# A change to a kernel

A Trainium2 kernel in raw Bass. Each change is traced through the code before it is run; then its result is given, and at the end why.

## The inputs

From the reference program:

~~~python
kernel_name = 'mk_gnn_resnorm_d2_gnn_r8_069c86'
~~~

The reference program's inputs, by name, type and shape:

~~~text
x: float32 [1250, 512]
src: int32 [21250]
dst: int32 [21250]
L0_gnn_W: float32 [512, 512]
L0_gnn_a: float32 [1024, 1]
L0_gnn_base_w: float32 [512, 512]
L0_gnn_spline_w: float32 [512, 512, 8]
L1_gnn_W1: float32 [512, 512]
L1_gnn_b1: float32 [512]
L1_gnn_W2: float32 [512, 512]
L1_gnn_b2: float32 [512]
L1_gnn_gamma: float32 [512]
L1_gnn_beta: float32 [512]
~~~

## The kernel

This version passes the check below. Parts that the changes do not touch are left out, as marked.

~~~python
import concourse.bass as bass
from concourse import mybir
from contextlib import ExitStack
F32 = mybir.dt.float32
R32 = mybir.dt.float32r
F16 = mybir.dt.float16
U16 = mybir.dt.uint16
I32 = mybir.dt.int32
ALU = mybir.AluOpType
ACT = mybir.ActivationFunctionType
AX = mybir.AxisListType
N = 1250
F = 512
P = 125
J = N // P
FT = F // 128
E = 21250
KC = E // P
CPB = KC // J
SLACK = 2
NB = 6
CH = 3
W = 418
NP = CH * W
EROWS = 85
EH = KC // EROWS
NS = 8
GRID_STEP = 2.0 / 5
GRID_0 = -3 * GRID_STEP - 1.0
SLOPE = 0.2
ABSENT = 1e30
EPS = 1e-5
HALF = J // 2
HW = HALF * P
STEPS = FT * (NS + 1)
IOTA = N + 2 * P
def at_least(eng, sem, value):
    if isinstance(value, int) and value <= 0:
        return
    eng.wait_ge(sem, value)
class CountingSemaphores:
    def __init__(self, sem, kind):
        self.onehot_ready = sem(kind + "_onehot_ready")
        self.chunks_summed = sem(kind + "_chunks_summed")
        self.block_taken = sem(kind + "_block_taken")
        self.staged = sem(kind + "_staged")
        self.turned = sem(kind + "_turned")
        self.turn_taken = sem(kind + "_turn_taken")
        self.masked = sem(kind + "_masked")
        self.max_ready = sem(kind + "_max_ready")
def pipeline(steps, *parts):
    for slot in range(-max(lead for lead, _ in parts), steps):
        for lead, part in parts:
            if 0 <= slot + lead < steps:
                part(slot + lead)
def gnn_kernel(nc, x, src, dst, W0, a0, base_w, spline_w, W1, b1, W2, b2, gamma, beta, out):
    ctx = ExitStack()
    with ctx:
        def keep(name, shape, dt):
            return ctx.enter_context(nc.sbuf_tensor(name, shape, dt))
        def region(name, size, *lives):
            made = []
            for life in lives:
                with ExitStack() as stack:
                    made += [stack.enter_context(nc.sbuf_tensor(*t)) for t in life]
            keep(name, [128, size // 4], F32)
            return made
        def sem(name):
            return ctx.enter_context(nc.semaphore(name))
        x_f = keep("x_f", [P, J, F], F32)
# ... lines 71 to 84 left out
        cols = keep("cols", [128, 4, FT], F32)
# ... lines 86 to 91 left out
        (e_i, e_f, a_row, dga, crc) = region(
            "place_0", 25088,
            [("e_i", [EROWS, 2, EH * P], I32), ("e_f", [EROWS, 2, EH * P], F32),
             ("a_row", [1, 2 * F], F32), ("dga", [128, 2, FT, 128], F32)],
            [("crc", [P, J, NP], U16)])
# ... lines 97 to 105 left out
        (ct, vb, ab, bb, sb_, w12, a1) = region(
            "place_2", 25088,
            [("ct", [P, J, NP], U16)],
            [("vb", [128, 2, HW], F32), ("ab", [128, 3, HW], F32), ("bb", [128, 2, HW], F32),
             ("sb_", [128, 3, HW], F32)],
            [("w12", [128, 2, FT, F], F32), ("a1", [128, FT, W], F32)])
        (pen, tm, t_b, wk, ph, pl, wh, wl, bh, bl, a1h, a1l, ch, ch2, cl) = region(
            "place_3", 20096,
            [("pen", [P, J, P], F32), ("tm", [P, J, P], F32), ("t_b", [P, NP], F32)],
            [("wk", [P, 5, W], F32), ("ph", [P, 2, W], R32), ("pl", [P, 2, W], R32)],
            [("wh", [128, 2, F], R32), ("wl", [128, 2, F], R32),
             ("bh", [128, 2, HW], R32), ("bl", [128, 2, HW], R32)],
            [("a1h", [128, FT, W], R32), ("a1l", [128, FT, W], R32),
             ("ch", [P, 2, W], R32), ("ch2", [P, W], R32), ("cl", [P, W], R32)])
        (s_b, zm_b, m_b, u_b, cb, hh, hl) = region(
            "place_4", 15072,
            [("s_b", [P, NP], F32), ("zm_b", [P, NP], F32), ("m_b", [P, NP], F32)],
            [("u_b", [128, 2, HW], F32), ("cb", [128, 3, HW], F32)],
            [("hh", [128, FT, W], R32), ("hl", [128, FT, W], R32)])
        (xh, xl, raw2, base2, raw3, base3, x1h, x1l) = region(
            "place_5", 40960,
            [("xh", [P, J, F], R32), ("xl", [P, J, F], R32)],
            [("raw2", [128, FT, 1024], F32), ("base2", [128, FT, 128], F32),
             ("raw3", [128, FT, 1024], F32), ("base3", [128, FT, 128], F32)],
            [("x1h", [P, J, F], R32), ("x1l", [P, J, F], R32)])
        (junk, wab, dgn, lob, hib, viol, agg, zt) = region(
            "place_6", 20096,
            [("junk", [128, 2, F], F32), ("wab", [P, 2, F], F32), ("dgn", [P, J, P], F32),
             ("lob", [P, KC + 18], F32), ("hib", [P, KC + 18], F32), ("viol", [P, KC + 2], F32)],
            [("agg", [128, FT, NP], F32)],
            [("zt", [128, FT, NP], F32)])
        raws = [raw0, raw1, raw2, raw3]
        bases = [base0, base1, base2, base3]
        ps = ctx.enter_context(nc.psum_tensor("ps", [128, 8, 512], F32))
        edges_in = sem("edges_in"); x_in = sem("x_in"); w_in = sem("w_in"); a_in = sem("a_in")
# ... lines 141 to 159 left out
        w_turned = sem("w_turned"); w_hi = sem("w_hi"); w_lo = sem("w_lo"); step_used = sem("step_used")
        added = sem("added"); ln_stat = sem("ln_stat"); ln_var = sem("ln_var"); ln_std = sem("ln_std")
        ln_rstd = sem("ln_rstd"); x1_ready = sem("x1_ready")
        x1_hi = sem("x1_hi"); x1_lo = sem("x1_lo"); mlp_hi = sem("mlp_hi"); mlp_lo = sem("mlp_lo")
        c_hi = sem("c_hi"); wide_hi = sem("wide_hi"); wide_lo = sem("wide_lo"); wide_used = sem("wide_used"); c_used = sem("c_used");
        h_hi = sem("h_hi"); h_lo = sem("h_lo"); m1_sum = sem("m1_sum"); a1_ready = sem("a1_ready")
# ... lines 166 to 170 left out
        PSW = [(3 * par, 3 * par + 3) for par in range(2)]
        def wide(par):
            return ps[0:P, PSW[par][0]:PSW[par][1], 0:W]
        def rows(t):
            return t.rearrange("p (c w) -> p c w", w=W)
        ROUNDS = ((0, 4), (4, 8), (8, J))
        TURN_AT = ((8, 10), (12, 14))
        def turn_block(pe, sems, b, r0, rounds, apart=1):
            at_least(pe, sems.staged, b + 1)
            for r in rounds:
                lo, hi = ROUNDS[r]
                bank = 6 + (r0 + r) % 2
                at_least(pe, sems.turn_taken, 3 * b + r - apart)
                for n, rt in enumerate(range(lo, hi)):
                    last = pe.transpose(ps[0:P, bank, n * P:(n + 1) * P], stage[:, rt * P:(rt + 1) * P],
                                        ident[0:P, 0:P])
                last.then_inc(sems.turned, 1)
        def take_block(act, sems, b, summed, par):
            at_least(act, sems.chunks_summed, summed)
            at_least(act, sems.turned, 3 * b)
            act.activation(rows(stage[:, :]), wide(par), ACT.Copy).then_inc(sems.staged, 1)
            act.activation(ct[:, bass.ds(b, 1), :].rearrange("p o (c w) -> p (o c) w", w=W), wide(par),
                           ACT.Copy).then_inc(sems.block_taken, 1)
        def take_turned(act, sems, b, r0):
            if isinstance(b, int) and b == 0:
                act.wait_ge(crc_padded, 1)
            for r, (lo, hi) in enumerate(ROUNDS):
                bank = 6 + (r0 + r) % 2
                at_least(act, sems.turned, 3 * b + r + 1)
                bankv = ps[0:P, bank, 0:(hi - lo) * P].rearrange("p (n c) -> p n c", c=P)
                act.activation(crc[:, lo:hi, bass.ds(b * P, P)], bankv, ACT.Copy)
                if r == 0:
                    at_least(act, sems.masked, b)
                act.activation(pen[:, lo:hi, :], bankv, ACT.Relu, bias=absent[0:P, :],
                               scale=-ABSENT).then_inc(sems.turn_taken, 1)
        def mask_block(pool, sems, b):
            at_least(pool, sems.turn_taken, 3 * (b + 1))
            at_least(pool, sems.max_ready, b)
            mask_tiles(pool, b, 0, J).then_inc(sems.masked, 1)
        def mask_tiles(eng, b, lo, hi):
            trow = t_b[:, bass.ds(b * P, P)].rearrange("p (o c) -> p o c", o=1).broadcast_to([P, hi - lo, P])
            return eng.tensor_tensor(tm[:, lo:hi, :], trow, pen[:, lo:hi, :], ALU.subtract)
        def max_block(dve, sems, b):
            at_least(dve, sems.masked, b + 1)
            dve.tensor_reduce(mxb[:, :, bass.ds(b, 1)], tm[:, :, :], AX.X, ALU.max).then_inc(sems.max_ready, 1)
        def chunk_free(b, m):
            if m >= NB:
                return CPB * b + m - NB + 3
            if isinstance(b, int) and b == 0:
                return (0, 0, 0, 0, 1, 2)[m]
            before = (12, 13, 14, 15, 16, 11)[m]
            return CPB * (b - 1) + before + 3
        def each_pair(eng, body):
            body(0, True, False)
            with eng.Fori(1, J // 2 - 1) as i:
                body(i, False, False)
            body(J // 2 - 1, False, True)
        ROW_BANKS = ((6, 7, 6), (0, 1, 2))
        LAST_BANKS = (6, 7, 0)
        LARGEST_BANKS = (1, 2, 5)
        SHARED = (9, 16)
        FIRST_SLOT = 4
        SUMMED = KC + SLACK
        def shared_count(b, m):
            return len(SHARED) * (b - 2) + SHARED.index(m) + 1
        def widths(c):
            return min(W, N - c * W)
        def chunk(c):
            return slice(c * W, (c + 1) * W)
        def diagonal(dve, diag, col, p, tiles):
            eye = ident[0:p, 0:p].rearrange("p (o c) -> p o c", o=1).broadcast_to([p, tiles, p])
            val = col.rearrange("p (t o) -> p t o", o=1).broadcast_to([p, tiles, p])
            return dve.tensor_tensor(diag, eye, val, ALU.mult)
        def layer_stats(dve, ready, stat, var, h):
            for j in range(h * HALF, (h + 1) * HALF):
                dve.wait_ge(ready, j + 1)
                dve.bn_stats(stats[:, j, :], x_f[:, j, :]).then_inc(stat, 1)
            for j in range(h * HALF, (h + 1) * HALF):
                dve.wait_ge(stat, j + 1)
                dve.bn_aggr(mv[:, j, :], stats[:, j, :]).then_inc(var, 1)
        def layer_std(act, var, std, h):
            act.wait_ge(var, (h + 1) * HALF)
            act.activation(rstd[:, h * HALF:(h + 1) * HALF], mv[:, h * HALF:(h + 1) * HALF, 1], ACT.Sqrt,
                           bias=eps[0:P, :]).then_inc(std, 1)
        def layer_scale(dve, std, step, ready, h):
            half = slice(h * HALF, (h + 1) * HALF)
            dve.wait_ge(std, h + 1)
            dve.reciprocal(rstd[:, half], rstd[:, half]).then_inc(step, 1)
            dve.wait_ge(step, h + 1)
            for j in range(h * HALF, (h + 1) * HALF):
                dve.tensor_scalar(x_f[:, j, :], x_f[:, j, :], mv[:, j, 0:1], rstd[:, j:j + 1],
                                  ALU.subtract, ALU.mult).then_inc(ready, 1)
        def skip_first(part):
            return lambda q: part(q) if q else None
        def spline(q):
            return q - q // (NS + 1) - 1
        def is_silu(q):
            return q % (NS + 1) == 0
        def each_block(eng, body):
            body(0)
            with eng.Fori(1, J - 1) as b:
                body(b)
        block = ctx.enter_context(nc.Block())
        @block.sync
        def _(sp):
# ... lines 276 to 278 left out
            sp.dma_start(w_st[:, :, :], W0.rearrange("(t p) o -> p t o", p=128)).then_inc(w_in, 16)
            sp.dma_start(x_f[:, :, :], x.rearrange("(j p) f -> p j f", p=P)).then_inc(x_in, 16)
            for i, v in enumerate((b1, b2, gamma, beta)):
                sp.dma_start(cols[:, i, :], v.rearrange("(t p) -> p t", p=128),
# ... lines 283 to 286 left out
            def load_raw(it):
                sp.dma_start(raws[it][:, :, :], sw[:, :, it * 1024:(it + 1) * 1024]).then_inc(raw_in[it], 16)
                sp.dma_start(bases[it][:, :, :], bw[:, :, it * 128:(it + 1) * 128]).then_inc(raw_in[it], 16)
# ... lines 290 to 294 left out
            load_raw(3)
            sp.wait_ge(basis_lo, 2 * STEPS)
            for i, v in enumerate((W1, W2)):
                sp.dma_start(w12[:, i, :, :], v.rearrange("(t p) o -> p t o", p=128)).then_inc(w12_in, 16)
            ov = out.rearrange("(j p) f -> p j f", p=P)
            for h in range(2):
                sp.wait_ge(out_ready, (h + 1) * HALF)
                sp.dma_start(ov[:, h * HALF:(h + 1) * HALF, :],
                             x_f[:, h * HALF:(h + 1) * HALF, :]).then_inc(stored, 16)
            sp.wait_ge(stored, 32)
        @block.gpsimd
        def _(pool):
# ... lines 307 to 326 left out
            def node_product(i, j, slot):
                at_least(pool, st_ready, (1 - i) * J + j - 1)
                pool.tensor_tensor(junk[0:P, slot:slot + 1, :], x_f[:, bass.ds(j, 1), :],
                                   wab[:, i:i + 1, :], ALU.mult).then_inc(product, 1)
# ... lines 331 to 335 left out
            pool.wait_ge(wa_wide, 1)
            pool.memset(crc[:, :, N:], 0).then_inc(crc_padded, 1)
            def pair(i, first, last):
                for par in range(2):
# ... lines 340 to 349 left out
                    pool.tensor_tensor(xl[:, bass.ds(b, 1), :], x_f[:, bass.ds(b, 1), :],
                                       xh[:, bass.ds(b, 1), :].bitcast(F32), ALU.subtract).then_inc(x_lo_ready, 1)
            each_pair(pool, pair)
            pool.wait_ge(flag_ready, 1)
# ... lines 354 to 357 left out
            def low_part(q):
                pool.wait_ge(p_hi, q + 1)
                at_least(pool, p_used, q - 1)
                pool.tensor_tensor(pl[:, q % 2, :], wk[:, q % 5, :], ph[:, q % 2, :].bitcast(F32),
                                   ALU.subtract).then_inc(p_lo, 1)
            pipeline(CH * J, (1, low_part))
            def basis_sum(q):
                if not is_silu(q):
                    pool.wait_ge(cubed, spline(q) + 1)
                    pool.tensor_tensor(sb_[:, q % 3, :], sb_[:, q % 3, :], bb[:, spline(q) % 2, :],
                                       ALU.add).then_inc(basis, 1)
            def basis_low(q):
                pool.wait_ge(basis_hi, q + 1)
                at_least(pool, step_used, q - 1)
                pool.tensor_tensor(bl[:, q % 2, :], sb_[:, q % 3, :], bh[:, q % 2, :].bitcast(F32),
                                   ALU.subtract).then_inc(basis_lo, 1)
            pipeline(2 * STEPS, (1, basis_low), (2, basis_sum))
            def hidden_low(c, t):
                pool.wait_ge(a1_hi, c * FT + t + 1)
                at_least(pool, m2_sum, c)
                pool.tensor_tensor(a1l[:, t, :], a1[:, t, :], a1h[:, t, :].bitcast(F32),
                                   ALU.subtract).then_inc(a1_lo, 1)
            for j in range(J):
                pool.wait_ge(x1_hi, j + 1)
                pool.tensor_tensor(x1l[:, j, :], x_f[:, j, :], x1h[:, j, :].bitcast(F32),
                                   ALU.subtract).then_inc(x1_lo, 1)
            for c in range(CH):
                for t in range(FT):
                    hidden_low(c, t)
        @block.scalar
        def _(act):
            act.wait_ge(consts, 4)
            act.activation(ones_r[:, :], ones[:, :], ACT.Copy).then_inc(consts_v, 1)
            act.wait_ge(wa_wide, 1)
            act.activation(wab[:, :, :], ps[0:P, 6:8, :], ACT.Copy).then_inc(wab_ready, 1)
            def node_sum(i, j, slot):
                act.wait_ge(product, (1 - i) * J + j + 1)
                act.activation(junk[0:P, slot, :], junk[0:P, slot, :], ACT.Copy,
                               accum_out=st[:, i, bass.ds(j, 1)]).then_inc(st_ready, 1)
            def take_row(i, row):
                for r, (lo, hi) in enumerate(ROUNDS):
                    act.wait_ge(st_wide, 3 * i + r + 1)
                    act.activation(row[:, lo * P:hi * P], ps[0:P, ROW_BANKS[i][r], 0:(hi - lo) * P], ACT.Copy)\
                       .then_inc(row_taken, 1)
                act.nop().then_inc(st_rows, 1)
            def onehot_src(b, m):
                k = CPB * b + m + SLACK
                if m != SHARED[0]:
                    act.wait_ge(onehot_act, shared_count(b, m) - 1)
                act.wait_ge(fast.chunks_summed, chunk_free(b, m))
                act.activation(off[:, :], iota[:, 0:NP], ACT.Abs, bias=ec[:, 0, bass.ds(k, 1)], scale=-1.0)\
                   .then_inc(off_ready, 1)
                act.wait_ge(off_ready, shared_count(b, m))
                act.activation(oh_src[:, m % NB, :], off[:, :], ACT.Relu, bias=ones[0:P, 0:1], scale=-1.0)\
                   .then_inc(onehot_act, 1)
# ... lines 413 to 439 left out
                def general_block(b):
                    take_block(act, slow, b, KC * (b + 1), 0)
                    take_turned(act, slow, b, 0)
# ... lines 443 to 450 left out
            def last_bank(r):
                lo, hi = ROUNDS[r]
                return ps[0:P, LAST_BANKS[r], 0:(hi - lo) * P].rearrange("p (n c) -> p n c", c=P)
            def last_counts(r):
                lo, hi = ROUNDS[r]
                act.activation(crc[:, lo:hi, (J - 1) * P:N], last_bank(r), ACT.Copy).then_inc(counts_ready, 1)
            def take_largest(r):
                lo, hi = ROUNDS[r]
                act.wait_ge(zm_wide, r + 1)
                act.activation(zm_b[:, lo * P:hi * P], ps[0:P, LARGEST_BANKS[r], 0:(hi - lo) * P], ACT.Copy)\
                   .then_inc(zm_row, 1)
            act.wait_ge(fast.masked, J - 1)
            for r, (lo, hi) in enumerate(ROUNDS):
                act.wait_ge(last_turned, r + 1)
                act.activation(pen[:, lo:hi, :], last_bank(r), ACT.Relu, bias=absent[0:P, :],
                               scale=-ABSENT).then_inc(pen_ready, 1)
            act.activation(rows(ct[:, J - 1, :]), wide(1), ACT.Copy).then_inc(last_taken, 1)
            take_largest(0)
            last_counts(0)
# ... lines 470 to 473 left out
            def high_part(q):
                act.wait_ge(p_ready, q + 1)
                at_least(act, p_used, q - 1)
                act.activation(ph[:, q % 2, :], wk[:, q % 5, :], ACT.Copy).then_inc(p_hi, 1)
            def exponential(q):
                act.wait_ge(shifted, q + 1)
                act.activation(wk[:, q % 5, :], wk[:, q % 5, :], ACT.Exp).then_inc(exped, 1)
            pipeline(CH * J, (1, high_part), (3, exponential))
            def distance(q):
                if not is_silu(q):
                    n = spline(q)
                    act.wait_ge(u_ready, n // NS + 1)
                    at_least(act, clipped, n - 1)
                    act.activation(vb[:, n % 2, :], u_b[:, n // NS % 2, :], ACT.Abs,
                                   bias=knot[:, n % NS:n % NS + 1]).then_inc(dist, 1)
            def square(q):
                at_least(act, basis_lo, q - 2)
                if is_silu(q):
                    g, it = q // STEPS, q % STEPS // (NS + 1)
                    act.activation(sb_[:, q % 3, :], agg[:, it, g * HW:(g + 1) * HW], ACT.Silu)\
                       .then_inc(silu_ready, 1)
                    return
                n = spline(q)
                act.wait_ge(clipped, n + 1)
                at_least(act, basis, n - 1)
                act.activation(sb_[:, q % 3, :], ab[:, n % 3, :], ACT.Square)
                act.activation(bb[:, n % 2, :], cb[:, n % 3, :], ACT.Square).then_inc(squared, 1)
            def weight_high(q):
                act.wait_ge(w_turned, q + 1)
                at_least(act, step_used, q - 1)
                act.activation(wh[:, q % 2, :], ps[:, 5 + q % 2, :], ACT.Copy).then_inc(w_hi, 1)
            def basis_high(q):
                if is_silu(q):
                    act.wait_ge(silu_ready, q // (NS + 1) + 1)
                else:
                    act.wait_ge(basis, spline(q) + 1)
                at_least(act, step_used, q - 1)
                act.activation(bh[:, q % 2, :], sb_[:, q % 3, :], ACT.Copy).then_inc(basis_hi, 1)
            Q = 2 * STEPS
            act.activation(spare[:, :], eps[:, :], ACT.Silu)
            act.wait_ge(p_used, CH * J)
            act.wait_ge(p_lo, CH * J)
# ... lines 516 to 518 left out
            basis_high(0)
            pipeline(Q, (1, skip_first(basis_high)), (1, skip_first(weight_high)), (3, skip_first(square)),
                     (5, distance),
                     (0, lambda q: layer_std(act, ln_var, ln_std, 0) if q == STEPS + 10 else None))
            layer_std(act, ln_var, ln_std, 1)
            def count_high(q):
                at_least(act, c_used, q - 1)
                act.activation(ch[:, q % 2, :], crc[:, q % J, chunk(q // J)], ACT.Copy).then_inc(c_hi, 1)
            def h_high(c):
                for t in range(FT):
                    act.wait_ge(c_used, (c + 1) * J)
                    at_least(act, m1_sum, c * FT)
                    act.activation(hh[:, t, :], ps[:, t, 0:W], ACT.Copy).then_inc(h_hi, 1)
            def hidden(c, t):
                act.wait_ge(m1_sum, c * FT + t + 1)
                at_least(act, a1_lo, (c - 1) * FT + t + 1)
                at_least(act, m2_sum, c * FT)
                act.activation(a1[:, t, :], ps[:, 4 + t, 0:W], ACT.Relu, bias=cols[:, 0, t:t + 1]).then_inc(a1_ready, 1)
            def hidden_high(c, t):
                act.wait_ge(a1_ready, c * FT + t + 1)
                act.activation(a1h[:, t, :], a1[:, t, :], ACT.Copy).then_inc(a1_hi, 1)
            def take_z(c):
                for t in range(FT):
                    act.wait_ge(m2_sum, c * FT + t + 1)
                    act.activation(zt[:, t, chunk(c)], ps[:, 4 + t, 0:W], ACT.Identity,
                                   bias=cols[:, 1, t:t + 1]).then_inc(z_ready, 1)
            def wide_counts_high(c):
                with act.If(general != 0):
                    for j in range(J):
                        at_least(act, wide_used, c * J + j)
                        act.activation(ch2[:, :], crc[:, j, chunk(c)], ACT.Copy).then_inc(wide_hi, 1)
                    act.nop()
            act.wait_ge(cols_in, 64)
            act.wait_ge(diag_added, J)
            for j in range(J):
                act.wait_ge(x1_ready, j + 1)
                if j == 0:
                    act.wait_ge(w_turned, Q)
                act.activation(x1h[:, j, :], x_f[:, j, :], ACT.Copy).then_inc(x1_hi, 1)
                count_high(j)
                if j in (3, 6):
                    i = (3, 6).index(j)
                    act.wait_ge(w12_in, 32)
                    act.activation((w1h, w2h)[i][:, :, :], w12[:, i, :, :], ACT.Copy).then_inc(mlp_hi, 1)
            wide_counts_high(0)
            h_high(0)
            for c in range(1, CH):
                for j in range(J):
                    count_high(c * J + j)
                    if 2 <= j < 2 + FT:
# ... lines 569 to 580 left out
            act.wait_ge(bn_var, FT)
            act.activation(bsc[:, :, 0], bmv[:, :, 1], ACT.Sqrt, bias=eps[:, :]).then_inc(bn_std, 1)
            act.wait_ge(bn_ready, 1)
            for t in range(2):
# ... lines 585 to 589 left out
        def _(dve):
# ... lines 591 to 621 left out
            def onehot(sems, k, slot, window, width, shared=False):
                if not shared:
                    dve.tensor_scalar(oh_src[:, slot, :], iota[:, 0:NP], ec[:, 0, bass.ds(k, 1)], None,
                                      ALU.is_equal)
                dve.tensor_scalar(oh_dst[:, slot, 0:width], iota[:, bass.ds(window * P, width)],
                                  ec[:, 1, bass.ds(k, 1)], None, ALU.is_equal).then_inc(sems.onehot_ready, 1)
# ... lines 628 to 652 left out
                def recount(b):
                    at_least(dve, slow.chunks_summed, KC * b)
                    onehot(slow, 0, 0, b, P)
                    with dve.Fori(1, KC) as k:
                        dve.wait_ge(slow.chunks_summed, KC * b + k)
                        onehot(slow, k, 0, b, P)
                def general_block(b):
                    recount(b)
                    max_block(dve, slow, b)
# ... lines 662 to 678 left out
            def softmax_maximum(r):
                cols_r = slice(ROUNDS[r][0] * P, NP if r == 2 else ROUNDS[r][1] * P)
                dve.wait_ge(zm_row, r + 1)
                dve.scalar_tensor_tensor(m_b[:, cols_r], zm_b[:, cols_r], SLOPE, zm_b[:, cols_r],
                                         ALU.mult, ALU.max).then_inc(m_row, 1)
            def lower(q):
                at_least(dve, p_lo, q - 4)
                dve.scalar_tensor_tensor(wk[:, q % 5, :], s_b[:, chunk(q // J)], st[:, 1, q % J:q % J + 1],
                                         zm_b[:, chunk(q // J)], ALU.add, ALU.min).then_inc(low, 1)
            def leak(q):
                if q == J:
                    dve.wait_ge(m_row, len(ROUNDS))
                dve.wait_ge(low, q + 1)
                dve.scalar_tensor_tensor(wk[:, q % 5, :], wk[:, q % 5, :], SLOPE, wk[:, q % 5, :],
                                         ALU.mult, ALU.max).then_inc(leaky, 1)
            def shift(q):
                dve.wait_ge(leaky, q + 1)
                dve.tensor_tensor(wk[:, q % 5, :], wk[:, q % 5, :], m_b[:, chunk(q // J)],
                                  ALU.subtract).then_inc(shifted, 1)
            def weigh(q):
                dve.wait_ge(exped, q + 1)
                dve.tensor_tensor(wk[:, q % 5, :], wk[:, q % 5, :], ct[:, q % J, chunk(q // J)],
                                  ALU.mult).then_inc(p_ready, 1)
            def position(n):
                at_least(dve, dist, NS * (n - 1))
                g, it = n // FT, n % FT
                dve.tensor_scalar(u_b[:, n % 2, :], agg[:, it, g * HW:(g + 1) * HW], 1.0 / GRID_STEP,
                                  -GRID_0 / GRID_STEP, ALU.mult, ALU.add).then_inc(u_ready, 1)
            def normalise(c):
                dve.wait_ge(den_sum, c + 1)
                dve.tensor_scalar(rden[:, :], ps[:, FT, 0:W], 0.5, None, ALU.max).then_inc(agg_ready, 1)
                dve.wait_ge(agg_ready, c * (FT + 1) + 1)
                dve.reciprocal(rden[:, :], rden[:, :]).then_inc(rden_ready, 1)
                dve.wait_ge(rden_ready, c + 1)
                dve.wait_ge(p_used, (c + 1) * J)
                for t in range(FT):
                    dve.tensor_tensor(agg[:, t, chunk(c)], ps[:, t, 0:W], rden[:, :], ALU.mult)\
                       .then_inc(agg_ready, 1)
                    if t == 0 and c == CH - 1:
                        position(0)
# ... lines 719 to 724 left out
            def clip(q):
                if not is_silu(q):
                    n = spline(q)
                    dve.wait_ge(dist, n + 1)
                    at_least(dve, cubed, n - 2)
                    dve.tensor_scalar(ab[:, n % 3, :], vb[:, n % 2, :], 2.0, 0.0, ALU.subtract, ALU.min)
                    dve.tensor_scalar(cb[:, n % 3, :], vb[:, n % 2, :], 1.0, 0.0, ALU.subtract, ALU.min)\
                       .then_inc(clipped, 1)
            def cube(q):
                if not is_silu(q):
                    n = spline(q)
                    dve.wait_ge(squared, n + 1)
                    dve.scalar_tensor_tensor(sb_[:, q % 3, :], sb_[:, q % 3, :], -1.0 / 6, ab[:, n % 3, :],
                                             ALU.mult, ALU.mult)
                    dve.scalar_tensor_tensor(bb[:, n % 2, :], bb[:, n % 2, :], 4.0 / 6, cb[:, n % 3, :],
                                             ALU.mult, ALU.mult).then_inc(cubed, 1)
            def weight_low(q):
                dve.wait_ge(w_hi, q + 1)
                dve.tensor_tensor(wl[:, q % 2, :], ps[:, 5 + q % 2, :], wh[:, q % 2, :].bitcast(F32),
                                  ALU.subtract).then_inc(w_lo, 1)
            def add_x(g):
                dve.wait_ge(step_used, (g + 1) * STEPS)
                for n in range(HALF):
                    j = g * HALF + n
                    dve.tensor_tensor(x_f[:, j, :], ps[0:P, n, :], x_f[:, j, :], ALU.add).then_inc(added, 1)
            Q = 2 * STEPS
            weight_low(0)
            def first_half(q):
                if q == STEPS - 1:
                    add_x(0)
                if 4 <= q < 4 + J:
                    rt = q - 4
                    dve.tensor_tensor(crc[:, rt, rt * P:(rt + 1) * P], crc[:, rt, rt * P:(rt + 1) * P],
                                      ident[0:P, 0:P], ALU.add).then_inc(diag_added, 1)
                if q == STEPS + 5:
                    layer_stats(dve, added, ln_stat, ln_var, 0)
                if q == STEPS + 12:
                    layer_scale(dve, ln_std, ln_rstd, x1_ready, 0)
            pipeline(Q, (2, cube), (4, clip), (1, skip_first(weight_low)),
                     (6, lambda q: position(q // (NS + 1)) if q and q % (NS + 1) == 0 else None), (0, first_half))
            add_x(1)
            layer_stats(dve, added, ln_stat, ln_var, 1)
            layer_scale(dve, ln_std, ln_rstd, x1_ready, 1)
            for i, (hi, lo) in enumerate(((w1h, w1l), (w2h, w2l))):
                dve.wait_ge(mlp_hi, i + 1)
                dve.tensor_tensor(lo[:, :, :], w12[:, i, :, :], hi[:, :, :].bitcast(F32), ALU.subtract)\
                   .then_inc(mlp_lo, 1)
            def batch_stats(c):
                for t in range(FT):
                    dve.wait_ge(z_ready, c * FT + t + 1)
                    dve.bn_stats(bstats[:, t, c, :], zt[:, t, c * W:c * W + widths(c)]).then_inc(bn_stat, 1)
            for c in range(CH):
                with dve.If(general != 0):
                    for j in range(J):
                        dve.wait_ge(wide_hi, c * J + j + 1)
                        at_least(dve, wide_used, c * J + j)
                        dve.tensor_tensor(cl[:, :], crc[:, j, chunk(c)], ch2[:, :].bitcast(F32),
                                          ALU.subtract).then_inc(wide_lo, 1)
                    dve.nop()
                for t in range(FT):
                    dve.wait_ge(h_hi, c * FT + t + 1)
                    dve.tensor_tensor(hl[:, t, :], ps[:, t, 0:W], hh[:, t, :].bitcast(F32), ALU.subtract)\
                       .then_inc(h_lo, 1)
                if c:
                    batch_stats(c - 1)
            batch_stats(CH - 1)
            dve.wait_ge(bn_stat, CH * FT)
# ... lines 792 to 795 left out
            dve.wait_ge(bn_step, 1)
            dve.tensor_tensor(bsc[:, :, 0], bsc[:, :, 0], cols[:, 2, :], ALU.mult).then_inc(bn_step, 1)
            dve.wait_ge(bn_step, 2)
            dve.tensor_tensor(bmv[:, :, 0], bmv[:, :, 0], bsc[:, :, 0], ALU.mult).then_inc(bn_step, 1)
            dve.wait_ge(bn_step, 3)
            dve.tensor_tensor(bsc[:, :, 1], cols[:, 3, :], bmv[:, :, 0], ALU.subtract).then_inc(bn_ready, 1)
            dve.wait_ge(bn_ready, 1)
            for t in range(2, FT):
# ... lines 804 to 814 left out
        def _(pe):
# ... lines 816 to 831 left out
            def spread_weights():
                for i in range(2):
                    pe.wait_ge(dga_ready, i + 1)
                    last = pe.matmul(ps[0:P, 6 + i, :], ones[:, 0:P],
                                     dga[:, i, :, :].rearrange("p t c -> p (t c)"), start=True, stop=True)
                last.then_inc(wa_wide, 1)
            def spread_row(i):
                pe.wait_ge(dgn_ready, i + 1)
                pe.wait_ge(*((fast.block_taken, J - 1) if i else (wab_ready, 1)))
                for r, (lo, hi) in enumerate(ROUNDS):
                    if i == 0:
                        at_least(pe, row_taken, r - 1)
                    pe.matmul(ps[0:P, ROW_BANKS[i][r], 0:(hi - lo) * P], ones[0:P, 0:P],
                              dgn[:, lo:hi, :].rearrange("p j c -> p (j c)"), start=True, stop=True)\
                      .then_inc(st_wide, 1)
            def count(slot, off, par, start, stop):
                for c in range(CH):
                    last = pe.matmul(ps[0:P, 3 * par + c, 0:W], oh_dst[:, slot, off:off + P],
                                     oh_src[:, slot, chunk(c)], start=start, stop=stop)
                return last
# ... lines 852 to 885 left out
                def recount(b, par):
                    pe.wait_ge(slow.onehot_ready, KC * b + 1)
                    count(0, 0, par, True, False).then_inc(slow.chunks_summed, 1)
                    with pe.Fori(1, KC - 1) as k:
                        pe.wait_ge(slow.onehot_ready, KC * b + k + 1)
                        count(0, 0, par, False, False).then_inc(slow.chunks_summed, 1)
                    pe.wait_ge(slow.onehot_ready, KC * (b + 1))
                    count(0, 0, par, False, True).then_inc(slow.chunks_summed, 1)
                def general_block(b):
                    at_least(pe, slow.block_taken, b)
                    recount(b, 0)
                    turn_block(pe, slow, b, 0, range(len(ROUNDS)), 0)
# ... lines 898 to 939 left out
            def turn_weight(q):
                it, c = q % STEPS // (NS + 1), q % (NS + 1) - 1
                at_least(pe, w_lo, q - 1)
                pe.wait_ge(raw_in[it], 32)
                for ot in range(FT):
                    if c >= 0:
                        w = raws[it][:, ot, :].rearrange("p (i c) -> p c i", c=NS)[:, c, :]
                    else:
                        w = bases[it][:, ot, :]
                    last = pe.transpose(ps[:, 5 + q % 2, ot * 128:(ot + 1) * 128], w, ident[:, :])
                last.then_inc(w_turned, 1)
            Q = 2 * STEPS
            turn_weight(0)
            for q in range(Q):
                if q + 1 < Q:
                    turn_weight(q + 1)
                pe.wait_ge(w_lo, q + 1)
                pe.wait_ge(basis_lo, q + 1)
                start, stop = q % STEPS == 0, q % STEPS == STEPS - 1
                for n in range(HALF):
                    if q == 0:
                        pe.wait_ge(agg_ready, CH * (FT + 1) if n < FT else (CH - 1) * (FT + 1) + 1)
                    if start and q:
                        pe.wait_ge(added, n + 1)
                    o, part = ps[0:P, n, :], slice(n * P, (n + 1) * P)
                    pe.matmul(o, bh[:, q % 2, part], wh[:, q % 2, :], start=start, stop=False)
                    pe.matmul(o, bh[:, q % 2, part], wl[:, q % 2, :], start=False, stop=False)
                    last = pe.matmul(o, bl[:, q % 2, part], wh[:, q % 2, :], start=False, stop=stop)
                last.then_inc(step_used, 1)
            def wide_counts(c):
                with pe.If(general != 0):
                    for j in range(J):
                        pe.wait_ge(wide_lo, c * J + j + 1)
                        for t in range(FT):
                            last = pe.matmul(ps[:, t, 0:W], x1h[:, j, t * 128:(t + 1) * 128], cl[:, :],
                                             start=False, stop=False)
                        last.then_inc(wide_used, 1)
                    pe.nop()
            def aggregate(c):
                for j in range(J):
                    q = c * J + j
                    if j == J - 1:
                        wide_counts(c)
                    pe.wait_ge(c_hi, q + 1)
                    pe.wait_ge(x1_lo, j + 1)
                    for t in range(FT):
                        if j == 0:
                            at_least(pe, h_lo, (c - 1) * FT + t + 1)
                            if c == 0 and t == 0:
                                pe.wait_ge(added, J)
                        o, part = ps[:, t, 0:W], slice(t * 128, (t + 1) * 128)
                        pe.matmul(o, x1h[:, j, part], ch[:, q % 2, :], start=j == 0, stop=False)
                        last = pe.matmul(o, x1l[:, j, part], ch[:, q % 2, :], start=False, stop=j == J - 1)
                    last.then_inc(c_used, 1)
            def layer(c, w_high, w_low, in_high, in_low, in_ready, taken, summed):
                for o_t in range(FT):
                    taken(o_t)
                    o = ps[:, 4 + o_t, 0:W]
                    for t in range(FT):
                        if o_t == 0:
                            pe.wait_ge(in_ready, c * FT + t + 1)
                        part = slice(o_t * 128, (o_t + 1) * 128)
                        pe.matmul(o, w_high[:, t, part], in_high[:, t, :], start=t == 0, stop=False)
                        pe.matmul(o, w_high[:, t, part], in_low[:, t, :], start=False, stop=False)
                        last = pe.matmul(o, w_low[:, t, part], in_high[:, t, :], start=False, stop=t == FT - 1)
                    last.then_inc(summed, 1)
            def hidden_layer(c):
                layer(c, w1h, w1l, hh, hl, h_lo,
                      lambda t: at_least(pe, z_ready, (c - 1) * FT + t + 1), m1_sum)
            def output_layer(c):
                layer(c, w2h, w2l, a1h, a1l, a1_lo,
                      lambda t: at_least(pe, a1_ready, c * FT + t + 1), m2_sum)
            aggregate(0)
            pe.wait_ge(mlp_lo, 1)
            hidden_layer(0)
            pe.wait_ge(mlp_lo, 2)
            for c in range(1, CH):
                aggregate(c)
                output_layer(c - 1)
                hidden_layer(c)
            output_layer(CH - 1)
            pe.wait_ge(z_normed, FT)
# ... lines 1022 to 1027 left out
_INS = ["x", "src", "dst", "L0_gnn_W", "L0_gnn_a", "L0_gnn_base_w", "L0_gnn_spline_w", "L1_gnn_W1", "L1_gnn_b1",
        "L1_gnn_W2", "L1_gnn_b2", "L1_gnn_gamma", "L1_gnn_beta"]
def kernel(**inputs):
# ... lines 1031 to 1036 left out
    for name in _INS:
        a = _np.ascontiguousarray(inputs[name])
        arrays[f"in_{name}"] = a
        args.append(nc.dram_tensor(f"in_{name}", a.shape, _mybir.dt.from_np(a.dtype), kind="ExternalInput").ap())
    args.append(nc.dram_tensor("out_0", (N, F), _mybir.dt.float32, kind="ExternalOutput").ap())
# ... lines 1042 to 1045 left out
~~~

## The check

Each version is built for the chip and then run in the instruction-level simulator with its race detector on. The run must end, and the outputs must be finite and agree with the reference within bounds. A version can fail by a data race, a semaphore race, a deadlock, NaN or inf, wrong values, a read of memory that it has not written, or a refusal by the build. The simulator fills memory that was never written with NaN and refuses most reads of bytes that still belong to an earlier tile.

## Change 1, to the kernel above

~~~diff
--- before.py
+++ after.py
@@ -109,31 +109,37 @@
             [("vb", [128, 2, HW], F32), ("ab", [128, 3, HW], F32), ("bb", [128, 2, HW], F32),
              ("sb_", [128, 3, HW], F32)],
             [("w12", [128, 2, FT, F], F32), ("a1", [128, FT, W], F32)])
-        (pen, tm, t_b, wk, ph, pl, wh, wl, bh, bl, a1h, a1l, ch, ch2, cl) = region(
-            "place_3", 20096,
+        (pen, tm, t_b, wk, ph, pl, wh, wl, bh, bl, a1h, a1l, ch1, wide_parts, ch0) = region(
+            "place_3", 20128,
             [("pen", [P, J, P], F32), ("tm", [P, J, P], F32), ("t_b", [P, NP], F32)],
             [("wk", [P, 5, W], F32), ("ph", [P, 2, W], R32), ("pl", [P, 2, W], R32)],
             [("wh", [128, 2, F], R32), ("wl", [128, 2, F], R32),
              ("bh", [128, 2, HW], R32), ("bl", [128, 2, HW], R32)],
-            [("a1h", [128, FT, W], R32), ("a1l", [128, FT, W], R32),
-             ("ch", [P, 2, W], R32), ("ch2", [P, W], R32), ("cl", [P, W], R32)])
+            [("a1h", [128, FT, W], R32), ("a1l", [128, FT, W], R32), ("ch1", [P, W], R32),
+             ("wide_parts", [P, 2, W], R32), ("ch0", [P, W], R32)])
+        ch_wide, cl = wide_parts[:, 0, :], wide_parts[:, 1, :]
+        ch = [ch0, ch1]
         (s_b, zm_b, m_b, u_b, cb, hh, hl) = region(
             "place_4", 15072,
             [("s_b", [P, NP], F32), ("zm_b", [P, NP], F32), ("m_b", [P, NP], F32)],
             [("u_b", [128, 2, HW], F32), ("cb", [128, 3, HW], F32)],
             [("hh", [128, FT, W], R32), ("hl", [128, FT, W], R32)])
-        (xh, xl, raw2, base2, raw3, base3, x1h, x1l) = region(
+        (xh, xl, raw2, base2, base3, raw3, x1_parts) = region(
             "place_5", 40960,
             [("xh", [P, J, F], R32), ("xl", [P, J, F], R32)],
             [("raw2", [128, FT, 1024], F32), ("base2", [128, FT, 128], F32),
-             ("raw3", [128, FT, 1024], F32), ("base3", [128, FT, 128], F32)],
-            [("x1h", [P, J, F], R32), ("x1l", [P, J, F], R32)])
+             ("base3", [128, FT, 128], F32), ("raw3", [128, FT, 1024], F32)],
+            [("x1_parts", [P, 2, 2, HALF, F], R32)])
         (junk, wab, dgn, lob, hib, viol, agg, zt) = region(
             "place_6", 20096,
             [("junk", [128, 2, F], F32), ("wab", [P, 2, F], F32), ("dgn", [P, J, P], F32),
              ("lob", [P, KC + 18], F32), ("hib", [P, KC + 18], F32), ("viol", [P, KC + 2], F32)],
             [("agg", [128, FT, NP], F32)],
             [("zt", [128, FT, NP], F32)])
+        def x1_high(j):
+            return x1_parts[:, j // HALF, 0, j % HALF, :]
+        def x1_low(j):
+            return x1_parts[:, j // HALF, 1, j % HALF, :]
         raws = [raw0, raw1, raw2, raw3]
         bases = [base0, base1, base2, base3]
         ps = ctx.enter_context(nc.psum_tensor("ps", [128, 8, 512], F32))
@@ -227,6 +233,9 @@
             body(J // 2 - 1, False, True)
         ROW_BANKS = ((6, 7, 6), (0, 1, 2))
         LAST_BANKS = (6, 7, 0)
+        H_BANKS = (7, 6, 5, 4)
+        ADD_ORDER = (range(HALF), (HALF - 1, *range(HALF - 1)))
+        SPLIT_AT = STEPS + (FT - 1) * (NS + 1) + 1
         LARGEST_BANKS = (1, 2, 5)
         SHARED = (9, 16)
         FIRST_SLOT = 4
@@ -242,8 +251,8 @@
             val = col.rearrange("p (t o) -> p t o", o=1).broadcast_to([p, tiles, p])
             return dve.tensor_tensor(diag, eye, val, ALU.mult)
         def layer_stats(dve, ready, stat, var, h):
+            dve.wait_ge(ready, (h + 1) * HALF)
             for j in range(h * HALF, (h + 1) * HALF):
-                dve.wait_ge(ready, j + 1)
                 dve.bn_stats(stats[:, j, :], x_f[:, j, :]).then_inc(stat, 1)
             for j in range(h * HALF, (h + 1) * HALF):
                 dve.wait_ge(stat, j + 1)
@@ -371,16 +380,19 @@
                 at_least(pool, step_used, q - 1)
                 pool.tensor_tensor(bl[:, q % 2, :], sb_[:, q % 3, :], bh[:, q % 2, :].bitcast(F32),
                                    ALU.subtract).then_inc(basis_lo, 1)
-            pipeline(2 * STEPS, (1, basis_low), (2, basis_sum))
+            def split_x1(j):
+                pool.wait_ge(x1_hi, j + 1)
+                pool.tensor_tensor(x1_low(j), x_f[:, j, :], x1_high(j).bitcast(F32),
+                                   ALU.subtract).then_inc(x1_lo, 1)
+            pipeline(2 * STEPS, (1, basis_low), (2, basis_sum),
+                     (0, lambda q: split_x1(q - SPLIT_AT) if 0 <= q - SPLIT_AT < HALF else None))
             def hidden_low(c, t):
                 pool.wait_ge(a1_hi, c * FT + t + 1)
                 at_least(pool, m2_sum, c)
                 pool.tensor_tensor(a1l[:, t, :], a1[:, t, :], a1h[:, t, :].bitcast(F32),
                                    ALU.subtract).then_inc(a1_lo, 1)
-            for j in range(J):
-                pool.wait_ge(x1_hi, j + 1)
-                pool.tensor_tensor(x1l[:, j, :], x_f[:, j, :], x1h[:, j, :].bitcast(F32),
-                                   ALU.subtract).then_inc(x1_lo, 1)
+            for j in range(HALF, J):
+                split_x1(j)
             for c in range(CH):
                 for t in range(FT):
                     hidden_low(c, t)
@@ -509,6 +521,10 @@
                     act.wait_ge(basis, spline(q) + 1)
                 at_least(act, step_used, q - 1)
                 act.activation(bh[:, q % 2, :], sb_[:, q % 3, :], ACT.Copy).then_inc(basis_hi, 1)
+            def x1_high_part(j):
+                act.wait_ge(x1_ready, j + 1)
+                act.wait_ge(w_turned, SPLIT_AT if j < HALF else Q)
+                act.activation(x1_high(j), x_f[:, j, :], ACT.Copy).then_inc(x1_hi, 1)
             Q = 2 * STEPS
             act.activation(spare[:, :], eps[:, :], ACT.Silu)
             act.wait_ge(p_used, CH * J)
@@ -519,49 +535,53 @@
             basis_high(0)
             pipeline(Q, (1, skip_first(basis_high)), (1, skip_first(weight_high)), (3, skip_first(square)),
                      (5, distance),
-                     (0, lambda q: layer_std(act, ln_var, ln_std, 0) if q == STEPS + 10 else None))
-            layer_std(act, ln_var, ln_std, 1)
+                     (0, lambda q: layer_std(act, ln_var, ln_std, 0) if q == STEPS + 10 else None),
+                     (0, lambda q: x1_high_part(q - SPLIT_AT) if 0 <= q - SPLIT_AT < HALF else None))
             def count_high(q):
                 at_least(act, c_used, q - 1)
-                act.activation(ch[:, q % 2, :], crc[:, q % J, chunk(q // J)], ACT.Copy).then_inc(c_hi, 1)
+                act.activation(ch[q % 2][:, :], crc[:, q % J, chunk(q // J)], ACT.Copy).then_inc(c_hi, 1)
             def h_high(c):
                 for t in range(FT):
                     act.wait_ge(c_used, (c + 1) * J)
                     at_least(act, m1_sum, c * FT)
-                    act.activation(hh[:, t, :], ps[:, t, 0:W], ACT.Copy).then_inc(h_hi, 1)
+                    act.activation(hh[:, t, :], ps[:, H_BANKS[t], 0:W], ACT.Copy).then_inc(h_hi, 1)
             def hidden(c, t):
                 act.wait_ge(m1_sum, c * FT + t + 1)
                 at_least(act, a1_lo, (c - 1) * FT + t + 1)
                 at_least(act, m2_sum, c * FT)
-                act.activation(a1[:, t, :], ps[:, 4 + t, 0:W], ACT.Relu, bias=cols[:, 0, t:t + 1]).then_inc(a1_ready, 1)
+                act.activation(a1[:, t, :], ps[:, t, 0:W], ACT.Relu, bias=cols[:, 0, t:t + 1]).then_inc(a1_ready, 1)
             def hidden_high(c, t):
                 act.wait_ge(a1_ready, c * FT + t + 1)
                 act.activation(a1h[:, t, :], a1[:, t, :], ACT.Copy).then_inc(a1_hi, 1)
             def take_z(c):
                 for t in range(FT):
                     act.wait_ge(m2_sum, c * FT + t + 1)
-                    act.activation(zt[:, t, chunk(c)], ps[:, 4 + t, 0:W], ACT.Identity,
+                    act.activation(zt[:, t, chunk(c)], ps[:, t, 0:W], ACT.Identity,
                                    bias=cols[:, 1, t:t + 1]).then_inc(z_ready, 1)
             def wide_counts_high(c):
                 with act.If(general != 0):
                     for j in range(J):
                         at_least(act, wide_used, c * J + j)
-                        act.activation(ch2[:, :], crc[:, j, chunk(c)], ACT.Copy).then_inc(wide_hi, 1)
+                        act.activation(ch_wide, crc[:, j, chunk(c)], ACT.Copy).then_inc(wide_hi, 1)
                     act.nop()
             act.wait_ge(cols_in, 64)
             act.wait_ge(diag_added, J)
-            for j in range(J):
-                act.wait_ge(x1_ready, j + 1)
-                if j == 0:
-                    act.wait_ge(w_turned, Q)
-                act.activation(x1h[:, j, :], x_f[:, j, :], ACT.Copy).then_inc(x1_hi, 1)
+            def mlp_high(i):
+                act.wait_ge(w12_in, 32)
+                act.activation((w1h, w2h)[i][:, :, :], w12[:, i, :, :], ACT.Copy).then_inc(mlp_hi, 1)
+            count_high(0)
+            act.wait_ge(step_used, Q)
+            for j in range(1, HALF):
                 count_high(j)
-                if j in (3, 6):
-                    i = (3, 6).index(j)
-                    act.wait_ge(w12_in, 32)
-                    act.activation((w1h, w2h)[i][:, :, :], w12[:, i, :, :], ACT.Copy).then_inc(mlp_hi, 1)
+            layer_std(act, ln_var, ln_std, 1)
+            for j in range(HALF, J):
+                x1_high_part(j)
+                count_high(j)
+                if j == HALF + 2:
+                    mlp_high(0)
             wide_counts_high(0)
             h_high(0)
+            mlp_high(1)
             for c in range(1, CH):
                 for j in range(J):
                     count_high(c * J + j)
@@ -744,7 +764,7 @@
                                   ALU.subtract).then_inc(w_lo, 1)
             def add_x(g):
                 dve.wait_ge(step_used, (g + 1) * STEPS)
-                for n in range(HALF):
+                for n in ADD_ORDER[g]:
                     j = g * HALF + n
                     dve.tensor_tensor(x_f[:, j, :], ps[0:P, n, :], x_f[:, j, :], ALU.add).then_inc(added, 1)
             Q = 2 * STEPS
@@ -765,10 +785,12 @@
             add_x(1)
             layer_stats(dve, added, ln_stat, ln_var, 1)
             layer_scale(dve, ln_std, ln_rstd, x1_ready, 1)
-            for i, (hi, lo) in enumerate(((w1h, w1l), (w2h, w2l))):
+            def mlp_low(i):
+                hi, lo = ((w1h, w1l), (w2h, w2l))[i]
                 dve.wait_ge(mlp_hi, i + 1)
                 dve.tensor_tensor(lo[:, :, :], w12[:, i, :, :], hi[:, :, :].bitcast(F32), ALU.subtract)\
                    .then_inc(mlp_lo, 1)
+            mlp_low(0)
             def batch_stats(c):
                 for t in range(FT):
                     dve.wait_ge(z_ready, c * FT + t + 1)
@@ -778,14 +800,16 @@
                     for j in range(J):
                         dve.wait_ge(wide_hi, c * J + j + 1)
                         at_least(dve, wide_used, c * J + j)
-                        dve.tensor_tensor(cl[:, :], crc[:, j, chunk(c)], ch2[:, :].bitcast(F32),
+                        dve.tensor_tensor(cl, crc[:, j, chunk(c)], ch_wide.bitcast(F32),
                                           ALU.subtract).then_inc(wide_lo, 1)
                     dve.nop()
                 for t in range(FT):
                     dve.wait_ge(h_hi, c * FT + t + 1)
-                    dve.tensor_tensor(hl[:, t, :], ps[:, t, 0:W], hh[:, t, :].bitcast(F32), ALU.subtract)\
+                    dve.tensor_tensor(hl[:, t, :], ps[:, H_BANKS[t], 0:W], hh[:, t, :].bitcast(F32), ALU.subtract)\
                        .then_inc(h_lo, 1)
-                if c:
+                if c == 0:
+                    mlp_low(1)
+                else:
                     batch_stats(c - 1)
             batch_stats(CH - 1)
             dve.wait_ge(bn_stat, CH * FT)
@@ -971,7 +995,7 @@
                     for j in range(J):
                         pe.wait_ge(wide_lo, c * J + j + 1)
                         for t in range(FT):
-                            last = pe.matmul(ps[:, t, 0:W], x1h[:, j, t * 128:(t + 1) * 128], cl[:, :],
+                            last = pe.matmul(ps[:, H_BANKS[t], 0:W], x1_high(j)[:, t * 128:(t + 1) * 128], cl,
                                              start=False, stop=False)
                         last.then_inc(wide_used, 1)
                     pe.nop()
@@ -986,15 +1010,17 @@
                         if j == 0:
                             at_least(pe, h_lo, (c - 1) * FT + t + 1)
                             if c == 0 and t == 0:
-                                pe.wait_ge(added, J)
-                        o, part = ps[:, t, 0:W], slice(t * 128, (t + 1) * 128)
-                        pe.matmul(o, x1h[:, j, part], ch[:, q % 2, :], start=j == 0, stop=False)
-                        last = pe.matmul(o, x1l[:, j, part], ch[:, q % 2, :], start=False, stop=j == J - 1)
+                                pe.wait_ge(w_lo, Q)
+                            if c == 0 and t == FT - 1:
+                                pe.wait_ge(added, HALF + 1)
+                        o, part = ps[:, H_BANKS[t], 0:W], slice(t * 128, (t + 1) * 128)
+                        pe.matmul(o, x1_high(j)[:, part], ch[q % 2][:, :], start=j == 0, stop=False)
+                        last = pe.matmul(o, x1_low(j)[:, part], ch[q % 2][:, :], start=False, stop=j == J - 1)
                     last.then_inc(c_used, 1)
             def layer(c, w_high, w_low, in_high, in_low, in_ready, taken, summed):
                 for o_t in range(FT):
                     taken(o_t)
-                    o = ps[:, 4 + o_t, 0:W]
+                    o = ps[:, o_t, 0:W]
                     for t in range(FT):
                         if o_t == 0:
                             pe.wait_ge(in_ready, c * FT + t + 1)
@@ -1011,10 +1037,12 @@
                       lambda t: at_least(pe, a1_ready, c * FT + t + 1), m2_sum)
             aggregate(0)
             pe.wait_ge(mlp_lo, 1)
+            pe.wait_ge(added, J)
             hidden_layer(0)
-            pe.wait_ge(mlp_lo, 2)
             for c in range(1, CH):
                 aggregate(c)
+                if c == 1:
+                    pe.wait_ge(mlp_lo, 2)
                 output_layer(c - 1)
                 hidden_layer(c)
             output_layer(CH - 1)
~~~

### Trace

1. The diff, hunk by hunk.
- place_3 grows 20096 to 20128; `ch`, `ch2`, `cl` become `ch1`, `wide_parts`, `ch0`.
- place_5: `base3` and `raw3` swap places; `x1h`, `x1l` become `x1_parts`, by halves.
- New constants `H_BANKS`, `ADD_ORDER`, `SPLIT_AT`; `layer_stats` waits for its whole half.
- Pool: `split_x1(0..4)` moves into the basis pipeline.
- ACT: `x1_high_part(0..4)` moves into the pipeline; `count_high`, `layer_std(…, 1)` and `mlp_high` are reordered.
- PSUM: aggregate moves to banks 7,6,5,4 and the layers to 0..3.
- DVE: `add_x` order, and `mlp_low(1)` after the first `hl` group.
- PE: waits `w_lo` Q, `added` 6, `added` J, and a later `mlp_lo` 2.

2. Numbers: J=10, HALF=5, HW=625, FT=4, STEPS=36, Q=72, SPLIT_AT=36+27+1=64.

3. place_3 bytes, each tensor rounded to 32 (the 20128 total fits that rounding). The basis life has wh 0–4096, wl –8192, bh –13216, bl –18240. The last life has a1h –6688, a1l –13376, ch1 –15072, wide_parts –18432, ch0 –20128. Does `count_high(0)`, issued before `act.wait_ge(step_used, Q)`, overwrite live `bl`? ch0 starts at 18432, beyond 18240; unrounded it is 18392 against 18192. The two older lives end near 15104. Disjoint. Its `crc` input follows `act.wait_ge(diag_added, J)`.
`count_high(1)` writes ch1, over `bl`; `step_used` 72 comes from the last matmul reading `bl`, so it is safe. wide_parts is written later still on ACT, and `cl` by DVE only after `wide_hi`.
The unpacking order matches the tuple. Growth is 32 bytes; the total cannot be formed, since allocations are left out.

4. place_5: raw2 0–16384, base2 –18432, base3 –20480, raw3 20480–36864. x1_parts half 0 is high 0–10240 and low –20480; half 1 is 20480–40960. Does the early `x1_high(0)` destroy a weight still needed? `turn_weight(63)` has it=63%36//9=3, c=-1, which is the last read of base3. raw2 and base2 end at q=62. `act.wait_ge(w_turned, SPLIT_AT …)` = 64 means turns 0..63 completed. Turns 64..71 read only raw3, in half 1, whose writers wait for `w_turned` 72. Pool writes `x1_low(j)` after `x1_hi` j+1, which follows the same wait. Closed.
The DMA side: `load_raw(3)`'s preceding waits are left out. The old raw3 at 18432–34816 already crossed xh and xl, as the new pair does; load_raw(2)'s destinations are unchanged. Nothing printed shows a new hazard.

5. Can the pool pipeline deadlock at slot 64? Order there: basis_low(65), basis_sum(66), then `split_x1(0)` waiting for `x1_hi` 1. ACT at slot 64 first runs these.
- basis_high(65): `basis` 58, from pool basis_sum(65) at slot 63; `step_used` 64, so PE step 63.
- weight_high(65): `w_turned` 66, turned by PE before step 64, needing `w_lo` 64.
- square(67): `basis_lo` 65, from pool basis_low(64) at slot 63; n=59, `clipped` 60, from DVE clip(67) at slot 63; `basis` 58.
- distance(69): n=61, `u_ready` 8 and `clipped` 60.
DVE slot 63 starts with cube(65), needing `squared` 58 from ACT square(65) at slot 62, then clip(67), needing `dist` 60 from distance(67), slot 62. None needs pool slot 64's split. basis_low(65) itself needs only the earlier basis_high(65). So ACT reaches `x1_high_part(0)`, whose `x1_ready` 1 came at DVE slot 48, after std at ACT slot 46. Slots 65–68 shift everything by one; slot 68 holds square(71), the last. No cycle.

6. `add_x(1)` now handles n=4,0,1,2,3. Does any count assume ascending j? `layer_stats` did, and now waits for 5 or 10. PE's `added, n+1` at q=36 concerns group 0, still ascending. The sixth `added` is therefore bank 4.
In aggregate(0), t=0 uses bank 7, t=1 bank 6, t=2 bank 5; `w_lo` 72 follows DVE weight_low(71) and, through `w_hi`, ACT's reads of 5 and 6. Earlier ACT reads of bank 7 precede `w_hi` on its strict FIFO queue. t=3 uses bank 4 after `added` 6. DVE then reads banks 0..3 while PE writes 4..7: the Trainium skill's PSUM page makes collisions a matter of bank and quadrant, and these banks differ.

7. Layers in banks 0..3. Could hidden_layer(0) hit add_x's reads? `pe.wait_ge(added, J)` comes directly before it. output_layer(c) bank t waits for `a1_ready`, set by ACT's reading of bank t; hidden_layer(c) waits for `z_ready` of c-1. aggregate(c) waits for `h_lo` of c-1, where DVE's read follows ACT's through `h_hi`. Readers `h_high`, `hl`, `wide_counts`, `hidden`, `take_z` all carry the new bank numbers. Each group starts once per bank (`start=j == 0`, `start=t == 0`), and no two open groups share a bank, so the first_mm clearing that the PSUM page describes harms nothing.

8. ACT after the pipeline: count_high(0..4) needs at most `c_used` 3. PE provides it with x1_lo 1..3, already available from the pool pipeline, and `added` 6, from DVE after `step_used` 72. Then layer_std waits for `ln_var` 10, which DVE computes without ACT. x1_high_part(5) needs `x1_ready` 6 from layer_scale. count_high(9) needs `c_used` 8, hence x1_lo 8: pool's `range(HALF, J)` loop. The chain advances.

9. MLP weights. mlp_high(0) comes at j=7, after `w_turned` 72 at j=5, preserving the old order for w1h, whose place is left out. DVE mlp_low(0) waits for it after finishing layer_scale. h_high(0) needs `c_used` 10, independent of `mlp_lo`; then ACT issues mlp_high(1). DVE runs `hl` first, then mlp_low(1). PE asks for `mlp_lo` 1 before hidden_layer(0) and 2 only after aggregate(1). `if c == 0: … else` keeps batch_stats(0) at c=1. Does ACT in c=1 wait for output_layer(0) before supplying counts? Lines 569 to 580 are left out; hidden(0,t) needs m1_sum, already produced before aggregate(1). That part is unchanged.

10. Values and operands. x1_high(j) and x1_low(j) are [P,F] views with a dense last dimension; j//5, j%5 covers ten distinct rows. `ch_wide` and `cl` are views, and `.bitcast` is already used on views. All are in SBUF, legal for Pool and as matmul inputs. The wide branch reads x1_high(9) before the `x1_lo` 10 wait, but `wide_lo` follows ACT's wide_counts_high, issued after all ten high parts.

11. Weighing: no fault was found. The riskiest access is ACT's early `x1_high` write over raw2, closed by `act.wait_ge(w_turned, SPLIT_AT if j < HALF else Q)`; next is bank 4, closed by `pe.wait_ge(added, HALF + 1)`. Left-out lines carry the remaining doubt. The forecast is a pass.

Verdict before the run: it passes the check (chance of passing: 90 in 100).

### Result

The version passed the check.

## Why change 1 passed

A near version failed with a data race:

~~~text
RaceCondition: Single-core race (core 0)
WRITE(ch0) without proper synchronization with prior op WRITE(hh) which is Activation instruction #582, but this WRITE is only synchronized with Activation instructions through #581.
Prior Instruction I-2364 : ACT Activation wait:S[c_used]>=10 out=[dt.float32r@hh_set:[[1672, 128], [1, 418]]] in=[dt.float32@ps_set+3584:[[4096, 128], [1, 418]], 0, 1, 0] func=ActivationFunctionType.Copy  update:S[h_hi]++1
Current Instruction I-2374 : ACT Activation wait:S[c_used]>=9 out=[dt.float32r@ch0_set:[[418, 125], [1, 418]]] in=[dt.uint16@crc_set+418:[[12540, 125], [1, 418]], 0, 1, 0] func=ActivationFunctionType.Copy  update:S[c_hi]++1
~~~

From that version to this one (the hunks that bear on the fault; 3 others are left out):

~~~diff
--- before.py
+++ after.py
@@ -110,6 +110,6 @@
              ("sb_", [128, 3, HW], F32)],
             [("w12", [128, 2, FT, F], F32), ("a1", [128, FT, W], F32)])
-        (pen, tm, t_b, wk, ph, pl, wh, wl, bh, bl, a1h, a1l, ch1, ch_wide, cl, ch0) = region(
-            "place_3", 20096,
+        (pen, tm, t_b, wk, ph, pl, wh, wl, bh, bl, a1h, a1l, ch1, wide_parts, ch0) = region(
+            "place_3", 20128,
             [("pen", [P, J, P], F32), ("tm", [P, J, P], F32), ("t_b", [P, NP], F32)],
             [("wk", [P, 5, W], F32), ("ph", [P, 2, W], R32), ("pl", [P, 2, W], R32)],
@@ -117,5 +117,6 @@
              ("bh", [128, 2, HW], R32), ("bl", [128, 2, HW], R32)],
             [("a1h", [128, FT, W], R32), ("a1l", [128, FT, W], R32), ("ch1", [P, W], R32),
-             ("ch_wide", [P, W], R32), ("cl", [P, W], R32), ("ch0", [P, W], R32)])
+             ("wide_parts", [P, 2, W], R32), ("ch0", [P, W], R32)])
+        ch_wide, cl = wide_parts[:, 0, :], wide_parts[:, 1, :]
         ch = [ch0, ch1]
         (s_b, zm_b, m_b, u_b, cb, hh, hl) = region(
~~~

The tightest place is the end of the last life of `place_3`. `region` lets each life close and then reserves only `keep(name, [128, size // 4], F32)`, so a life longer than `size` runs into what follows. The code decides this; the 32-byte rounding of each tensor is inferred, and the message bears it out.

Near version: a1h and a1l end at 13376. Three [P, W] tensors of 1672 bytes, each rounded to 1696, put `ch0` at 18464, with its data ending at 20136. That is 40 bytes past 20096, where `place_4` likely begins with `hh`.

The message names that pair. I-2364 writes `hh` from ps+3584, which is bank 7. I-2374 writes `ch0` for q=10 and waits only for `c_used` 9, which does not cover the earlier `hh` write.

In the passing version `wide_parts` packs two rows into 3344 bytes, rounded to 3360. `ch0` then starts at 18432 and its data ends at 20104, or 20128 rounded, inside `"place_3", 20128`.

Counted the same way, `cl` of the starting kernel also ended at 20104 against 20096. It is written only under `dve.If(general != 0)`; whether that branch ran is not shown.

On a chip. No chip run of this version is shown, and a pass in the simulator leaves that open.

The trace in hindsight. The forecast was right. Step 3 decided it: its 20128 matches the region size, and the near run's message supports the rounding it assumed. It compared lives with each other, though, and never asked what an overrun of the declared size would hit, so the final ranking names other accesses as riskiest.

Step 7 is false in "Readers `h_high`, `hl`, `wide_counts`": `wide_counts` writes those banks by matmul.

Step 5 is false in "needs only the earlier basis_high(65)": `basis_low(65)` also waits for `step_used` 64. `basis_high(65)` has already waited for the same count, so the conclusion stands.

Step 10's closing rests on issue order ("issued after all ten high parts") in a branch that is not shown to run. The bank 7 remark in step 6 likewise leans on queue order. Steps 4 and 9 rest partly on left-out lines. The pass settles, in the simulator, the doubts about deadlock and about the early `x1_high` write.

To carry over. When a change splits or reorders tensors inside a hand-sized overlay region, add up each life with every tensor rounded to 32 bytes and compare its end with the declared size, then name the buffer that follows.
